# A change to a kernel

A Trainium2 kernel in raw Bass. Each change is traced through the code before it is run; then its result is given, and at the end why.

## The inputs

From the reference program:

~~~python
kernel_name = 'mk_prb_d1_jaxref_r4_c64dc7'
_drawn_inputs = setup_inputs
def setup_inputs(seed: int=0):
    np.random.seed(seed)
    _w = jnp.asarray
    def _L0_attn_setup():
        import jax, jax.numpy as jnp
        import numpy as np
        DIM = 256
        EPS = 1e-05
        def _layernorm(x, w, b):
            mu = jnp.mean(x, axis=-1, keepdims=True)
            var = jnp.mean(jnp.square(x - mu), axis=-1, keepdims=True)
            return (x - mu) * jax.lax.rsqrt(var + EPS) * w + b
        key = jax.random.key(seed)
        ks = jax.random.split(key, 7)
        C = DIM
        x = jax.random.normal(ks[0], (4, 1024, C), dtype=jnp.float32)
        norm_w = jnp.ones((C,), dtype=jnp.float32)
        norm_b = jnp.zeros((C,), dtype=jnp.float32)
        s = 1.0 / np.sqrt(C)
        qkv_w = jax.random.uniform(ks[1], (3 * C, C), dtype=jnp.float32, minval=-s, maxval=s)
        qkv_b = jax.random.uniform(ks[2], (3 * C,), dtype=jnp.float32, minval=-s, maxval=s)
        proj_w = jax.random.uniform(ks[3], (C, C), dtype=jnp.float32, minval=-s, maxval=s)
        proj_b = jax.random.uniform(ks[4], (C,), dtype=jnp.float32, minval=-s, maxval=s)
        return {'x': x, 'norm_w': norm_w, 'norm_b': norm_b, 'qkv_w': qkv_w, 'qkv_b': qkv_b, 'proj_w': proj_w, 'proj_b': proj_b}
    _L0_attn_in = _L0_attn_setup()
    def _L0_ffn_setup():
        import jax, jax.numpy as jnp
        import numpy as np
        B, S, D, H, E = (8, 512, 256, 1024, 16)
        key = jax.random.key(seed)
        ks = jax.random.split(key, 4)
        sd = 1.0 / np.sqrt(D).astype(np.float32)
        sh = 1.0 / np.sqrt(H).astype(np.float32)
        return {'x': jax.random.normal(ks[0], (B, S, D), jnp.float32), 'Wg': jax.random.normal(ks[1], (D, E), jnp.float32) * sd, 'bg': jnp.zeros((E,), jnp.float32), 'W1': jax.random.normal(ks[2], (E, D, H), jnp.float32) * sd, 'b1': jnp.zeros((E, H), jnp.float32), 'W2': jax.random.normal(ks[3], (E, H, D), jnp.float32) * sh, 'b2': jnp.zeros((E, D), jnp.float32)}
    _L0_ffn_in = _L0_ffn_setup()
    _d = {'L0_attn_x': _L0_attn_in['x'], 'L0_attn_norm_w': _L0_attn_in['norm_w'], 'L0_attn_norm_b': _L0_attn_in['norm_b'], 'L0_attn_qkv_w': _L0_attn_in['qkv_w'], 'L0_attn_qkv_b': _L0_attn_in['qkv_b'], 'L0_attn_proj_w': _L0_attn_in['proj_w'], 'L0_attn_proj_b': _L0_attn_in['proj_b'], 'L0_ffn_Wg': _L0_ffn_in['Wg'], 'L0_ffn_bg': _L0_ffn_in['bg'], 'L0_ffn_W1': _L0_ffn_in['W1'], 'L0_ffn_b1': _L0_ffn_in['b1'], 'L0_ffn_W2': _L0_ffn_in['W2'], 'L0_ffn_b2': _L0_ffn_in['b2']}
    _x0 = _d['L0_attn_x']
    _d['L0_attn_x'] = jax.random.normal(jax.random.fold_in(jax.random.key(seed), 1), (4, 2048, 256), dtype=_x0.dtype)
    del _x0
    return _d
def setup_inputs(seed=0):
    import zlib
    import numpy as np
    out = dict(_drawn_inputs(seed))
    spreads = {'L0_attn_norm_w': (1.0, 0.2),
     'L0_attn_norm_b': (0.0, 0.1),
     'L0_ffn_bg': (0.0, 0.8),
     'L0_ffn_b1': (0.0, 0.8),
     'L0_ffn_b2': (0.0, 2.0)}
    factors = {'L0_attn_proj_b': 50.537, 'L0_ffn_Wg': 6.164, 'L0_ffn_W1': 7.359, 'L0_ffn_W2': 6.08}
    for name, (base, spread) in spreads.items():
        noise = np.random.default_rng([zlib.crc32(name.encode()), seed]).standard_normal(out[name].shape)
        drawn = base * np.exp(spread * noise) if base else spread * noise
        out[name] = jnp.asarray(drawn.astype(out[name].dtype))
    for name, factor in factors.items():
        out[name] = (out[name] * factor).astype(out[name].dtype)
    return out
~~~

## The kernel

This version passes the check below. Parts that the changes do not touch are left out, as marked.

~~~python
from contextlib import ExitStack
import concourse.bass as bass
from concourse import mybir
from concourse.alu_op_type import AluOpType as ALU
ACT = mybir.ActivationFunctionType
F32 = mybir.dt.float32
F32R = mybir.dt.float32r
U32 = mybir.dt.uint32
AX = mybir.AxisListType.X
P = 128
NB = 4
T = 2048
C = 256
KC = C // P
J = T // P
PAIRS = J // 2
E = 16
H = 1024
HC = H // P
NTOK = NB * T
CAP = -(-NTOK // E)
S = CAP // P
EPS = 1e-5
# ... lines 24 to 29 stand in the diff
    xrows = x.rearrange("b t c -> (b t) c")
    orows = out.rearrange("b t c -> (b t) c")
    xb = x.rearrange("b (p j) c -> b p j c", j=J)
    ob = out.rearrange("b (p j) c -> b p j c", j=J)
    with ExitStack() as ctx:
        def sb(name, shape, dt=F32, stack=None):
            return (stack or ctx).enter_context(nc.sbuf_tensor(name, shape, dt))
        def sem(name):
            return ctx.enter_context(nc.semaphore(name))
        def two(name, shape, dt=F32, stack=None):
            return [sb(f"{name}{q}", shape, dt, stack) for q in range(2)]
        bank = [ctx.enter_context(nc.psum_tensor(f"bank{n}", [P, 512], F32)) for n in range(8)]
        tr_ps, g_ps, lg_ps, o_ps = bank[0:2], bank[2:4], bank[4:6], bank[6:8]
        h_ps, y_ps, xt_ps = bank[0:4], bank[4:6], bank[6:8]
        ident = sb("ident", [P, P])
        tri = sb("tri", [P, P])
        ones = sb("ones", [P, P])
# ... lines 47 to 51 left out
        wp = sb("wp", [P, KC, C])
        wpT = sb("wpT", [P, KC, C])
# ... lines 54 to 57 left out
        bp = sb("bp", [P, C])
        AT = sb("AT", [P, KC, C + 1])
        Acol = sb("Acol", [P, KC])
        Alast = sb("Alast", [P, 1])
        Bm = sb("Bm", [P, KC, C])
# ... lines 63 to 75 stand in the diff
        stds = two("stds", [P, 2, J])
        var2 = two("var2", [P, 2, J])
# ... lines 78 to 85 stand in the diff
        key = sb("key", [P, J, E])
        onehot = sb("onehot", [P, E, J])
# ... lines 88 to 91 left out
        dst = two("dst", [P, J], U32)
        meta = two("meta", [P, J, META])
# ... lines 94 to 98 left out
        ids = sb("ids", [P, E * S], U32)
        idx_x = two("idx_x", [P, S], U32)
# ... lines 101 to 124 stand in the diff
        consts_made = sem("consts_made")
        attn_w_loaded = sem("attn_w_loaded")
        router_w_loaded = sem("router_w_loaded")
        x_loaded = [[sem(f"x_loaded{q}{h}") for h in range(2)] for q in range(2)]
        table_zeroed = sem("table_zeroed")
# ... lines 130 to 132 left out
        w_hi_ready = sem("w_hi_ready")
        w_lo_ready = sem("w_lo_ready")
# ... lines 135 to 147 stand in the diff
        exp_ready = sem("exp_ready")
        count_ready = sem("count_ready")
        prefix_done = sem("prefix_done")
        chain_done = sem("chain_done")
        chain_saved = sem("chain_saved")
        meta_ready = sem("meta_ready")
        meta_scattered = [sem(f"meta_scattered{q}") for q in range(2)]
        o_done = sem("o_done")
        o_summed = sem("o_summed")
        o_stored = [sem(f"o_stored{q}") for q in range(2)]
# ... lines 158 to 160 left out
        gate_passed = sem("gate_passed")
# ... lines 162 to 174 left out
        def weight_piece(q, n):
# ... lines 176 to 178 left out
            return w2[:, ks, :], w2_hi[q][:, ks, :], w2_lo[q][:, ks, :]
        block = ctx.enter_context(nc.Block())
        @block.sync
        def _(sp):
# ... lines 183 to 190 stand in the diff
            sp.dma_start(nw[:], norm_w.rearrange("(a c) -> a c", a=1).to_broadcast([P, C])).then_inc(attn_w_loaded, 16)
            sp.dma_start(nb_[:], norm_b.rearrange("(a c) -> a c", a=1).to_broadcast([P, C])).then_inc(attn_w_loaded, 16)
            with nc.allow_non_contiguous_dma(reason="768 bias values, one by one on their partitions"):
# ... lines 194 to 199 stand in the diff
            sp.dma_start(table.rearrange("(p r) m -> p (r m)", p=P), zeros[:]).then_inc(table_zeroed, 16)
            def load_weights(e):
                sp.dma_start(w1[:], W1[bass.ds(e, 1)].rearrange("a (k p) h -> p (a k) h", p=P)).then_inc(w1_loaded, 16)
                sp.dma_start(w2[:], W2[bass.ds(e, 1)].rearrange("a (k p) c -> p (a k) c", p=P)).then_inc(w2_loaded, 16)
            def load_bias(e, q):
                sp.dma_start(b2b[q][:], b2[bass.ds(e, 1)].to_broadcast([P, C])).then_inc(b2_loaded[q], 16)
            load_weights(0)
            load_bias(0, 0)
            load_bias(1, 1)
            for b in range(NB):
# ... lines 210 to 216 stand in the diff
                    load_x(b + 2)
            sp.wait_ge(w_lo_ready, PIECES)
            load_weights(1)
            with sp.Fori(1, E // 2) as i:
                for q in range(2):
                    sp.wait_ge(w_lo_ready, PIECES * 2 * i + PIECES * q)
                    load_weights(2 * i + q)
                    sp.wait_ge(res_ready, 2 * i - 1 + q)
                    load_bias(2 * i + q, q)
            for q in range(2):
                sp.wait_ge(res_stored[q], E // 2 * S * 16)
        @block.gpsimd
        def _(pool):
# ... lines 230 to 237 stand in the diff
                           allow_small_or_imprecise_dtypes=True).then_inc(consts_made, 1)
            pool.wait_ge(consts_made, 7)
            nc.gpsimd.affine_select(out=ident[:], in_=ones[:], compare_op=ALU.is_equal, fill=0.0, base=0,
                                    pattern=[[-1, P]], channel_multiplier=1).then_inc(consts_made, 1)
# ... lines 242 to 255 stand in the diff
            slots = rec[:].rearrange("p (n m) -> p n m", m=META)
            nc.gpsimd.tensor_scalar(idf[:, 0, :], slots[:, :, 0], 0.0, SKIP, ALU.is_equal, ALU.mult).then_inc(ids_ready, 1)
            nc.gpsimd.tensor_scalar(idf[:, 1, :], slots[:, :, 0], 1.0, None, ALU.subtract).then_inc(ids_ready, 1)
            pool.wait_ge(ids_ready, 2)
            nc.gpsimd.tensor_tensor(idf[:, 2, :], idf[:, 0, :], idf[:, 1, :], ALU.add).then_inc(ids_ready, 1)
            pool.wait_ge(ids_ready, 3)
# ... lines 262 to 273 stand in the diff
                wait_for(idx_copied, base + copied[0], gates)
            def gather_x(e, q, base=0, gates=0):
                take_index(idx_x[q], e, base, gates)
                for s in range(S):
                    nc.gpsimd.indirect_dma_start(
                        out=xg[q][:, s, :], out_offset=None, in_=xrows,
                        in_offset=bass.IndirectOffsetOnAxis(ap=idx_x[q][:, s:s + 1], axis=0),
                        bounds_check=NTOK - 1, oob_is_err=False).then_inc(xg_loaded[q], 16)
# ... lines 282 to 318 left out
        def _(pe):
# ... lines 320 to 333 left out
            for mc in range(KC):
                for oc in range(KC):
                    mm(bank[4][:, mc:mc + 1], wqkv[:, oc, mc * P:(mc + 1) * P], wqkv[:, KC + oc, C:C + 1],
                       start=(oc == 0), stop=(oc == KC - 1))
# ... lines 338 to 344 stand in the diff
                       start=(oc == 0), stop=(oc == KC - 1))
            for oc in range(KC):
# ... lines 347 to 382 stand in the diff
                           start=(k == 0), stop=(k == KC - 1))
                for k in range(KC):
                    last = mm(pb[:, 0:C], G[:, k, C:C + 1].to_broadcast([P, P]), Bm[:, k, :],
# ... lines 386 to 392 stand in the diff
                           start=(k == 0), stop=(k == KC - 1))
                for k in range(KC):
                    last = mm(pb[:, 0:C], AT[:, k, C:C + 1].to_broadcast([P, P]), Tm[:, k, :],
                              start=(k == 0), stop=(k == KC - 1))
# ... lines 397 to 439 stand in the diff
            def xn_transposes(e, q):
                pe.wait_ge(xn_ready, e + 1)
                for c in range(KC):
                    for s in range(S):
                        last = nc.tensor.transpose(xt_ps[c][:, s * P:(s + 1) * P],
                                                   xn[q][:, s, c * P:(c + 1) * P], ident[:])
# ... lines 446 to 452 stand in the diff
                        pe.wait_ge(h_hi_ready, HC * e + n - 3)
                    cols = slice(n * P, (n + 1) * P)
                    for c in range(KC):
                        mm(h_ps[n % 4][:], w1_hi[q][:, c, cols], xnT_hi[:, c, :], start=(c == 0), stop=False)
                        mm(h_ps[n % 4][:], w1_hi[q][:, c, cols], xnT_lo[:, c, :], start=False, stop=False)
                        last = mm(h_ps[n % 4][:], w1_lo[q][:, c, cols], xnT_hi[:, c, :], start=False, stop=(c == KC - 1))
# ... lines 459 to 464 stand in the diff
                    rows = slice(s * P, (s + 1) * P)
                    y = y_ps[s // 2][:, s % 2 * C:(s % 2 + 1) * C]
                    for n in range(HC):
                        if s == 0:
                            pe.wait_ge(h_lo_ready, HC * e + n + 3)
                        mm(y, hT_hi[:, n, rows], w2_hi[q][:, n, :], start=(n == 0), stop=False)
                        mm(y, hT_hi[:, n, rows], w2_lo[q][:, n, :], start=False, stop=False)
                        last = mm(y, hT_lo[:, n, rows], w2_hi[q][:, n, :], start=False, stop=(n == HC - 1))
                    if s % 2 == 1:
                        last.then_inc(y_done, 1)
            pe.wait_ge(o_summed, NB * PAIRS)
            xn_transposes(0, 0)
            with pe.Fori(0, E // 2 - 1) as i:
                expert(i, 0)
                expert(i, 1)
            expert(E // 2 - 1, 0)
# ... lines 481 to 506 stand in the diff
            act.dma_start(rec[:].rearrange("p (e m) -> p e m", e=E),
                          table.rearrange("(e p s) m -> p e (s m)", e=E, s=S)).then_inc(rec_loaded, 16)
            def round_weights(e, q, pieces):
                for n in pieces:
# ... lines 511 to 513 left out
                    nc.scalar.activation(hi, raw, ACT.Copy).then_inc(w_hi_ready, 1)
            def round_xnT(e):
                for c in range(KC):
                    act.wait_ge(xt_done, 2 * e + c + 1)
                    nc.scalar.activation(xnT_hi[:, c, :], xt_ps[c][:], ACT.Copy).then_inc(xnT_hi_ready, 1)
            def hidden(e):
                for n in range(HC):
                    act.wait_ge(h_done, HC * e + n + 1)
                    act.wait_ge(h_lo_ready, HC * e + n + 1)
# ... lines 523 to 528 stand in the diff
                act.wait_ge(o_stored[q], NB // 2 * 32)
            with act.Fori(0, E // 2 - 1) as i:
# ... lines 531 to 539 left out
        def _(dve):
# ... lines 541 to 543 left out
            def link(op):
                op.then_inc(dve_chain, 1)
                at[0] += 1
                dve.wait_ge(dve_chain, start[0] + at[0])
            dve.wait_ge(attn_w_loaded, 96)
            for o in range(6):
                link(v.tensor_tensor_reduce(L[:].rearrange("p j e -> p (j e)"), wqkv[:, o, 0:C], nb_[:], 1.0, 0.0,
                                            ALU.mult, ALU.add, dots[:, o:o + 1]))
            v.tensor_tensor(wqkv[:, :, 0:C], wqkv[:, :, 0:C], nw[:].rearrange("p (a c) -> p a c", a=1).to_broadcast([P, 6, C]),
                            ALU.mult)
# ... lines 554 to 603 stand in the diff
                return ap.rearrange("p (a e) -> p a e", a=1).to_broadcast([P, J, E])
            def route_1(b, q):
                dve.wait_ge(logits_done, b + 1)
                link(v.tensor_tensor(key[:], lg_ps[q][:, 0:J * E].rearrange("p (j e) -> p j e", e=E), over_e(s2[q][:]), ALU.mult))
                link(v.tensor_tensor(L[:], key[:], over_j(bgb[:]), ALU.add))
                link(v.tensor_reduce(r1[:, 0, :], L[:], AX, ALU.max))
                v.tensor_tensor(D[:], L[:], over_e(r1[:, 0, :]), ALU.subtract).then_inc(shifted_ready, 1)
# ... lines 611 to 619 left out
            def route_2(b, q):
# ... lines 621 to 628 left out
                v.tensor_copy(meta[q][:, :, 1], mean[q][:])
                v.tensor_copy(meta[q][:, :, 2], rstd[q][:, 0, :])
                dve.wait_ge(exp_ready, b + 1)
# ... lines 632 to 696 stand in the diff
            v.memset(s1[:, 6, :], 0.0).then_inc(y_free, 2)
            v.memset(s1[:, 7, :], 0.0).then_inc(h_lo_ready, 2)
            def record(e, s, m):
                return rec[:, bass.ds((e * S + s) * META + m, 1)]
            def normalise_rows(i, q, e):
                dve.wait_ge(xg_loaded[q], 16 * S * (i + 1))
                for s in range(S):
                    last = v.tensor_scalar(xn[q][:, s, :], xg[q][:, s, :], record(e, s, 1), record(e, s, 2),
# ... lines 705 to 708 left out
            def low_weights(e, q, pieces):
                for n in pieces:
                    raw, hi, lo = weight_piece(q, n)
                    dve.wait_ge(w_hi_ready, PIECES * e + n + 1)
                    low(lo, raw, hi).then_inc(w_lo_ready, 1)
# ... lines 714 to 720 left out
            def expert(i, q, last_one=False):
# ... lines 722 to 730 left out
                for s in range(S):
                    last = v.scalar_tensor_tensor(res[q][:, s, :], b2b[q][:], record(e, s, 3), res[q][:, s, :],
# ... lines 733 to 736 left out
                for s in range(S):
                    if s % 2 == 0:
                        dve.wait_ge(y_done, 2 * e + s // 2 + 1)
                    last = v.scalar_tensor_tensor(res[q][:, s, :], y_ps[s // 2][:, s % 2 * C:(s % 2 + 1) * C],
                                                  record(e, s, 3), res[q][:, s, :], ALU.mult, ALU.add)
                    if s == 1:
                        last.then_inc(y_free, 1)
# ... lines 744 to 752 stand in the diff
            at[0] = 0
            with dve.Fori(0, E // 2 - 1) as i:
# ... lines 755 to 764 left out
def kernel(**inputs):
# ... lines 766 to 770 left out
    for name in _INS:
        a = np.ascontiguousarray(inputs[name])
        arrays[f"in_{name}"] = a
        args.append(nc.dram_tensor(f"in_{name}", a.shape, mybir.dt.from_np(a.dtype), kind="ExternalInput").ap())
# ... lines 775 to 778 left out
~~~

## The check

Each version is built for the chip and then run in the instruction-level simulator with its race detector on. The run must end, and the outputs must be finite and agree with the reference within bounds. A version can fail by a data race, a semaphore race, a deadlock, NaN or inf, wrong values, a read of memory that it has not written, or a refusal by the build. The simulator fills memory that was never written with NaN and refuses most reads of bytes that still belong to an earlier tile.

## Change 1, to the kernel above

~~~diff
--- before.py
+++ after.py
@@ -24,6 +24,7 @@
 ZW = C + 2
 SKIP = 2.0 * NTOK
 PIECES = 4
+HALVES = (slice(0, J // 2), slice(J // 2, J))
 META = 4
 def program(nc, x, norm_w, norm_b, qkv_w, qkv_b, proj_w, proj_b, Wg, bg, W1, b1, W2, b2, out):
     table = nc.dram_tensor("slot_records", (E * CAP, META), F32).ap()
@@ -63,13 +64,17 @@
         Blast = sb("Blast", [P, C])
         Bsum = sb("Bsum", [P, C])
         wg = sb("wg", [P, KC, E])
+        wg_hi = sb("wg_hi", [P, KC, E], F32R)
+        wg_lo = sb("wg_lo", [P, KC, E], F32R)
         bgb = sb("bgb", [P, E])
         b1rows = sb("b1rows", [P, P])
         b1T = sb("b1T", [P, E * HC])
         G = sb("G", [P, KC, C + 1])
         Tm = sb("Tm", [P, KC, C])
         Tlast = sb("Tlast", [P, C])
-        M = two("M", [P, KC, C])
+        M = wp
+        M_hi = two("M_hi", [P, KC, C], F32R)
+        M_lo = two("M_lo", [P, KC, C], F32R)
         cb = two("cb", [P, C])
         st = sb("st", [P, J, 6])
         s1 = sb("s1", [P, 8, J])
@@ -78,8 +83,7 @@
         mean = two("mean", [P, J])
         rstd = two("rstd", [P, 2, J])
         s2 = two("s2", [P, J])
-        rp1 = two("rp1", [P, J])
-        nmr = two("nmr", [P, J])
+        back = two("back", [P, J])
         L = sb("L", [P, J, E])
         D = sb("D", [P, J, E])
         Ex = sb("Ex", [P, J, E])
@@ -101,24 +105,25 @@
         idx_o = two("idx_o", [P, S], U32)
         gate = sb("gate", [P, 2])
         xg = two("xg", [P, S, C])
-        w1_hi = [sb("w1_hi0", [P, KC, H], F32R)]
-        w1_lo = [sb("w1_lo0", [P, KC, H], F32R)]
-        w2_hi = [sb("w2_hi0", [P, HC, C], F32R)]
-        w2_lo = [sb("w2_lo0", [P, HC, C], F32R)]
         early = ctx.enter_context(ExitStack())
-        xs = two("xs", [P, J, C], stack=early)
-        z = two("z", [P, J, ZW], stack=early)
-        zT = two("zT", [P, KC, T], stack=early)
-        osb = [t[:, :, 0:C] for t in z]
+        z_hi = sb("z_hi", [P, J, ZW], F32R, early)
+        z_lo = sb("z_lo", [P, J, ZW], F32R, early)
+        xz = two("xz", [P, J, C], stack=early)
+        zT = two("zT", [P, 2, KC, T], F32R, early)
         early.close()
+        w1_hi, w1_lo, w2_hi, w2_lo = [], [], [], []
+        def split_weights(q):
+            w1_hi.append(sb(f"w1_hi{q}", [P, KC, H], F32R))
+            w1_lo.append(sb(f"w1_lo{q}", [P, KC, H], F32R))
+            w2_hi.append(sb(f"w2_hi{q}", [P, HC, C], F32R))
+            w2_lo.append(sb(f"w2_lo{q}", [P, HC, C], F32R))
+        split_weights(0)
+        sb("pad", [P, 2 * J * (ZW - C)])
+        split_weights(1)
         xn = two("xn", [P, S, C])
         xnT_hi = sb("xnT_hi", [P, KC, CAP], F32R)
         xnT_lo = sb("xnT_lo", [P, KC, CAP], F32R)
         hT_hi = sb("hT_hi", [P, HC, CAP], F32R)
-        w1_hi.append(sb("w1_hi1", [P, KC, H], F32R))
-        w1_lo.append(sb("w1_lo1", [P, KC, H], F32R))
-        w2_hi.append(sb("w2_hi1", [P, HC, C], F32R))
-        w2_lo.append(sb("w2_lo1", [P, HC, C], F32R))
         res = two("res", [P, S, C])
         relu = two("relu", [P, CAP])
         hT_lo = sb("hT_lo", [P, HC, CAP], F32R)
@@ -135,13 +140,16 @@
         b1_loaded = sem("b1_loaded")
         setup_pe = sem("setup_pe")
         setup_dve = sem("setup_dve")
+        setup_act = sem("setup_act")
         dve_chain = sem("dve_chain")
         var_ready = sem("var_ready")
         std_ready = sem("std_ready")
         z_ready = sem("z_ready")
+        z_hi_ready = sem("z_hi_ready")
+        z_lo_ready = sem("z_lo_ready")
+        z_used = sem("z_used")
         tr_done = sem("tr_done")
         zT_ready = sem("zT_ready")
-        g_done = sem("g_done")
         g_saved = sem("g_saved")
         logits_done = sem("logits_done")
         shifted_ready = sem("shifted_ready")
@@ -183,8 +191,7 @@
             def load_x(b):
                 for h in range(2):
                     js = slice(h * J // 2, (h + 1) * J // 2)
-                    sp.dma_start(xs[b % 2][:, js, :], xb[b, :, js, :]).then_inc(x_loaded[b % 2][h], 16)
-            load_x(0)
+                    sp.dma_start(xz[b % 2][:, js, :], xb[b, :, js, :]).then_inc(x_loaded[b % 2][h], 16)
             sp.dma_start(wg[:], Wg.rearrange("(k p) e -> p k e", p=P)).then_inc(router_w_loaded, 16)
             sp.dma_start(bgb[:], bg.rearrange("(a e) -> a e", a=1).to_broadcast([P, E])).then_inc(router_w_loaded, 16)
             sp.dma_start(wqkv[:, :, 0:C], qkv_w.rearrange("(k p) c -> p k c", p=P)).then_inc(attn_w_loaded, 16)
@@ -194,6 +201,7 @@
                 sp.dma_start(qkvb[:], qkv_b.rearrange("(k p) -> p k", p=P)).then_inc(attn_w_loaded, 16)
             sp.dma_start(wp[:], proj_w.rearrange("(k p) c -> p k c", p=P)).then_inc(attn_w_loaded, 16)
             sp.dma_start(bp[:], proj_b.rearrange("(a c) -> a c", a=1).to_broadcast([P, C])).then_inc(attn_w_loaded, 16)
+            load_x(0)
             sp.dma_start(b1rows[:], b1.rearrange("e (k p) -> (e k) p", p=P)).then_inc(b1_loaded, 16)
             load_x(1)
             sp.wait_ge(consts_made, 1)
@@ -210,7 +218,7 @@
                 for h in range(2):
                     sp.wait_ge(o_summed, PAIRS * b + PAIRS // 2 * (h + 1))
                     js = slice(h * J // 2, (h + 1) * J // 2)
-                    sp.dma_start(ob[b, :, js, :], osb[b % 2][:, js, :]).then_inc(o_stored[b % 2], 16)
+                    sp.dma_start(ob[b, :, js, :], xz[b % 2][:, js, :]).then_inc(o_stored[b % 2], 16)
                 if b + 2 < NB:
                     sp.wait_ge(o_stored[b % 2], 32 * (b // 2 + 1))
                     sp.wait_ge(meta_scattered[b % 2], 16 * J * (b // 2 + 1))
@@ -230,8 +238,8 @@
             nc.gpsimd.memset(zeros[:], 0.0).then_inc(consts_made, 1)
             nc.gpsimd.memset(ones[:], 1.0).then_inc(consts_made, 1)
             nc.gpsimd.memset(scan_mask[:], 1.0).then_inc(consts_made, 1)
-            nc.gpsimd.memset(z[0][:, :, C:ZW], 1.0).then_inc(consts_made, 1)
-            nc.gpsimd.memset(z[1][:, :, C:ZW], 1.0).then_inc(consts_made, 1)
+            nc.gpsimd.memset(z_hi[:, :, C:ZW].bitcast(F32), 1.0).then_inc(consts_made, 1)
+            nc.gpsimd.memset(z_lo[:, :, C:ZW].bitcast(F32), 0.0).then_inc(consts_made, 1)
             nc.gpsimd.iota(rev[:], pattern=[[-1, E]], base=E, channel_multiplier=0,
                            allow_small_or_imprecise_dtypes=True).then_inc(consts_made, 1)
             nc.gpsimd.iota(token1[:], pattern=[[T, NB], [1, J]], base=1, channel_multiplier=J,
@@ -242,14 +250,32 @@
             nc.gpsimd.affine_select(out=tri[:], in_=ones[:], compare_op=ALU.is_gt, fill=0.0, base=0,
                                     pattern=[[1, P]], channel_multiplier=-1).then_inc(consts_made, 1)
             nc.gpsimd.memset(scan_mask[:, :, 0:1], 0.0).then_inc(consts_made, 1)
-            pool.wait_ge(table_zeroed, 16)
-            for b in range(NB):
-                pool.wait_ge(meta_ready, b + 1)
+            passed = [0]
+            def wait_for(semaphore, value, gates=0):
+                pool.wait_ge(gate_passed, gates + passed[0])
+                pool.wait_ge(semaphore, value)
+                nc.gpsimd.tensor_tensor(gate[:], ones[:, 0:2], ones[:, 0:2], ALU.add).then_inc(gate_passed, 1)
+                passed[0] += 1
+            def low_z(b, q):
+                for k in range(PAIRS):
+                    js = slice(2 * k, 2 * k + 2)
+                    pool.wait_ge(z_hi_ready, PAIRS * b + k + 1)
+                    nc.gpsimd.tensor_tensor(z_lo[:, js, 0:C], xz[q][:, js, :], z_hi[:, js, 0:C].bitcast(F32),
+                                            ALU.subtract).then_inc(z_lo_ready, 1)
+            def scatter_records(b, q, gates):
+                wait_for(meta_ready, b + 1, gates)
                 for j in range(J):
                     nc.gpsimd.indirect_dma_start(
-                        out=table, out_offset=bass.IndirectOffsetOnAxis(ap=dst[b % 2][:, j:j + 1], axis=0),
-                        in_=meta[b % 2][:, j, :], in_offset=None, bounds_check=E * CAP - 1,
-                        oob_is_err=False).then_inc(meta_scattered[b % 2], 16)
+                        out=table, out_offset=bass.IndirectOffsetOnAxis(ap=dst[q][:, j:j + 1], axis=0),
+                        in_=meta[q][:, j, :], in_offset=None, bounds_check=E * CAP - 1,
+                        oob_is_err=False).then_inc(meta_scattered[q], 16)
+            pool.wait_ge(table_zeroed, 16)
+            with pool.Fori(0, NB // 2) as i:
+                low_z(2 * i, 0)
+                low_z(2 * i + 1, 1)
+                scatter_records(2 * i, 0, 2 * i)
+                scatter_records(2 * i + 1, 1, 2 * i)
+            passed[0] = NB
             for q in range(2):
                 nc.gpsimd.memset(xg[q][:], 0.0).then_inc(idx_copied, 1)
             pool.wait_ge(rec_loaded, 16)
@@ -262,12 +288,6 @@
             nc.gpsimd.tensor_copy(ids[:], idf[:, 2, :]).then_inc(ids_ready, 1)
             pool.wait_ge(ids_ready, 4)
             copied = [2]
-            passed = [0]
-            def wait_for(semaphore, value, gates=0):
-                pool.wait_ge(gate_passed, gates + passed[0])
-                pool.wait_ge(semaphore, value)
-                nc.gpsimd.tensor_tensor(gate[:], ones[:, 0:2], ones[:, 0:2], ALU.add).then_inc(gate_passed, 1)
-                passed[0] += 1
             def take_index(to, e, base, gates):
                 copied[0] += 1
                 nc.gpsimd.tensor_copy(to[:], ids[:, bass.ds(e * S, S)]).then_inc(idx_copied, 1)
@@ -338,7 +358,7 @@
             for oc in range(KC):
                 mm(bank[4][:, KC:KC + 1], wqkv[:, oc, C:C + 1].to_broadcast([P, P]), wqkv[:, KC + oc, C:C + 1],
                    start=(oc == 0), stop=(oc == KC - 1))
-            pe.wait_ge(setup_dve, 2)
+            pe.wait_ge(setup_act, 2)
             for kc in range(KC):
                 for oc in range(KC):
                     mm(bank[5][:, kc * C:(kc + 1) * C], wqkv[:, 2 * KC + oc, kc * P:(kc + 1) * P], wpT[:, oc, :],
@@ -347,36 +367,42 @@
                 last = mm(bank[6][:, 0:C], wqkv[:, 2 * KC + oc, C:C + 1].to_broadcast([P, P]), wpT[:, oc, :],
                           start=(oc == 0), stop=(oc == KC - 1))
             last.then_inc(setup_pe, 1)
-            pe.wait_ge(setup_dve, 3)
-            pe.wait_ge(router_w_loaded, 32)
-            def transposes(q, k):
-                for u in range(2):
+            pe.wait_ge(setup_act, 9)
+            pe.wait_ge(setup_dve, 2)
+            def transposes(j):
+                for h, part in enumerate((z_hi, z_lo)):
                     for c in range(KC):
-                        last = nc.tensor.transpose(tr_ps[k % 2][:, (c * 2 + u) * P:(c * 2 + u + 1) * P],
-                                                   z[q][:, 2 * k + u, c * P:(c + 1) * P], ident[:])
+                        last = nc.tensor.transpose(tr_ps[j % 2][:, (h * KC + c) * P:(h * KC + c + 1) * P],
+                                                   part[:, j, c * P:(c + 1) * P].bitcast(F32), ident[:])
                 last.then_inc(tr_done, 1)
-            def gram(q, k):
-                for u in range(2):
-                    j = 2 * k + u
-                    for c in range(KC):
-                        last = mm(g_ps[c][:, 0:C + 1], z[q][:, j, c * P:(c + 1) * P], z[q][:, j, 0:C + 1],
-                                  start=(j == 0), stop=(j == J - 1))
-                if k == PAIRS - 1:
-                    last.then_inc(g_done, 1)
-            def logits(q, k):
-                for u in range(2):
-                    j = 2 * k + u
-                    for c in range(KC):
-                        last = mm(lg_ps[q][:, j * E:(j + 1) * E], zT[q][:, c, j * P:(j + 1) * P], wg[:, c, :],
-                                  start=(c == 0), stop=(c == KC - 1))
-                if k == PAIRS - 1:
+            def gram(j):
+                for c in range(KC):
+                    cols = slice(c * P, (c + 1) * P)
+                    right = slice(c * P, ZW)
+                    g = g_ps[c][:, right]
+                    mm(g, z_hi[:, j, cols], z_hi[:, j, right], start=(j == 0), stop=False)
+                    mm(g, z_hi[:, j, cols], z_lo[:, j, right], start=False, stop=False)
+                    last = mm(g, z_lo[:, j, cols], z_hi[:, j, right], start=False, stop=(j == J - 1))
+                if j % 2 == 1:
+                    last.then_inc(z_used, 1)
+            def logits(q, j):
+                tok = slice(j * P, (j + 1) * P)
+                lg = lg_ps[q][:, j * E:(j + 1) * E]
+                for c in range(KC):
+                    mm(lg, zT[q][:, 0, c, tok], wg_hi[:, c, :], start=(c == 0), stop=False)
+                    mm(lg, zT[q][:, 0, c, tok], wg_lo[:, c, :], start=False, stop=False)
+                    last = mm(lg, zT[q][:, 1, c, tok], wg_hi[:, c, :], start=False, stop=(c == KC - 1))
+                if j == J - 1:
                     last.then_inc(logits_done, 1)
             def prefix(q, b):
                 pe.wait_ge(count_ready, b + 1)
                 mm(lg_ps[q][:, J * E:J * E + E], tri[:], count[:, :, J - 1], start=True, stop=False)
                 mm(lg_ps[q][:, J * E:J * E + E], ones[:], total[q][:], start=False, stop=True).then_inc(prefix_done, 1)
+            def chain_g(pb, b):
+                pe.wait_ge(g_saved, b + 2)
+                nc.tensor.transpose(pb[:, C:C + P], G[:, 0, P:C], ident[:]).then_inc(chain_done, 1)
             def chain_t(pa, pb, b):
-                pe.wait_ge(g_saved, b + 2)
+                pe.wait_ge(chain_saved, 3 * b + 1)
                 for c in range(KC):
                     for k in range(KC):
                         mm(pa[:, c * C:(c + 1) * C], G[:, k, c * P:(c + 1) * P], Bm[:, k, :],
@@ -386,7 +412,7 @@
                               start=(k == 0), stop=(k == KC - 1))
                 last.then_inc(chain_done, 1)
             def chain_m(pa, pb, b):
-                pe.wait_ge(chain_saved, 2 * b + 1)
+                pe.wait_ge(chain_saved, 3 * b + 2)
                 for c in range(KC):
                     for k in range(KC):
                         mm(pa[:, c * C:(c + 1) * C], AT[:, k, c * P:(c + 1) * P], Tm[:, k, :],
@@ -397,43 +423,51 @@
                 last.then_inc(chain_done, 1)
             def out_pair(q, k):
                 for u in range(2):
-                    j = 2 * k + u
+                    tok = slice((2 * k + u) * P, (2 * k + u + 1) * P)
+                    o = o_ps[k % 2][:, u * C:(u + 1) * C]
                     for c in range(KC):
-                        last = mm(o_ps[k % 2][:, u * C:(u + 1) * C], zT[q][:, c, j * P:(j + 1) * P], M[q][:, c, :],
-                                  start=(c == 0), stop=(c == KC - 1))
+                        mm(o, zT[q][:, 0, c, tok], M_hi[q][:, c, :], start=(c == 0), stop=False)
+                        mm(o, zT[q][:, 0, c, tok], M_lo[q][:, c, :], start=False, stop=False)
+                        last = mm(o, zT[q][:, 1, c, tok], M_hi[q][:, c, :], start=False, stop=(c == KC - 1))
                 last.then_inc(o_done, 1)
             with pe.Fori(0, NB // 2) as i:
                 for q in range(2):
                     b = 2 * i + q
-                    pe.wait_ge(z_ready, PAIRS * b + 1)
-                    transposes(q, 0)
-                    for k in range(PAIRS):
-                        if k + 1 < PAIRS:
-                            pe.wait_ge(z_ready, PAIRS * b + k + 2)
-                            transposes(q, k + 1)
-                        if k == 0:
+                    pe.wait_ge(z_lo_ready, PAIRS * b + 1)
+                    transposes(0)
+                    for j in range(J):
+                        if j + 1 < J:
+                            if j % 2 == 1:
+                                pe.wait_ge(z_lo_ready, PAIRS * b + (j + 1) // 2 + 1)
+                            transposes(j + 1)
+                        if j == 0:
                             pe.wait_ge(g_saved, b + 1)
-                        gram(q, k)
-                        pe.wait_ge(zT_ready, PAIRS * b + k + 1)
-                        logits(q, k)
-                        if q == 1 and k == 1:
-                            chain_t(o_ps[0], o_ps[1], 2 * i)
-                        if q == 1 and k == 3:
-                            prefix(0, 2 * i)
-                        if q == 1 and k == 4:
-                            chain_m(o_ps[0], o_ps[1], 2 * i)
-                pe.wait_ge(chain_saved, 4 * i + 2)
+                        gram(j)
+                        pe.wait_ge(zT_ready, J * b + j + 1)
+                        logits(q, j)
+                        if q == 1:
+                            if j == 1:
+                                chain_g(o_ps[1], 2 * i)
+                            if j == 3:
+                                chain_t(o_ps[0], o_ps[1], 2 * i)
+                            if j == 7:
+                                prefix(0, 2 * i)
+                            if j == 10:
+                                chain_m(o_ps[0], o_ps[1], 2 * i)
+                pe.wait_ge(chain_saved, 6 * i + 3)
                 for k in range(PAIRS):
                     if k >= 2:
                         pe.wait_ge(o_summed, PAIRS * 2 * i + k - 1)
                     out_pair(0, k)
                     if k == 0:
+                        chain_g(tr_ps[1], 2 * i + 1)
+                    if k == 1:
                         chain_t(tr_ps[0], tr_ps[1], 2 * i + 1)
                     if k == 2:
                         prefix(1, 2 * i + 1)
-                    if k == 3:
+                    if k == 4:
                         chain_m(tr_ps[0], tr_ps[1], 2 * i + 1)
-                pe.wait_ge(chain_saved, 4 * i + 4)
+                pe.wait_ge(chain_saved, 6 * i + 6)
                 for k in range(PAIRS):
                     pe.wait_ge(o_summed, PAIRS * (2 * i + 1) + k - 1)
                     out_pair(1, k)
@@ -446,7 +480,7 @@
                     last.then_inc(xt_done, 1)
             def expert(i, q, last_one=False):
                 e = 2 * i + q
-                pe.wait_ge(w_lo_ready, PIECES * (e + 1))
+                pe.wait_ge(w_lo_ready, PIECES * e + PIECES // 2)
                 pe.wait_ge(xnT_lo_ready, 2 * e + 2)
                 for n in range(HC):
                     if n >= 4:
@@ -459,6 +493,7 @@
                     last.then_inc(h_done, 1)
                 if not last_one:
                     xn_transposes(e + 1, 1 - q)
+                pe.wait_ge(w_lo_ready, PIECES * e + PIECES)
                 for s in range(S):
                     if s % 2 == 0:
                         pe.wait_ge(y_free, 2 * e + s // 2 + 1)
@@ -481,26 +516,49 @@
             expert(E // 2 - 1, 1, last_one=True)
         @block.scalar
         def _(act):
-            def roots(q, b):
-                act.wait_ge(var_ready, b + 1)
-                nc.scalar.activation(stds[q][:], var2[q][:], ACT.Sqrt).then_inc(std_ready, 1)
-            def save_zT(q, b, k):
-                act.wait_ge(tr_done, PAIRS * b + k + 1)
-                nc.scalar.activation(zT[q][:, :, 2 * k * P:(2 * k + 2) * P],
-                                     tr_ps[k % 2][:].rearrange("p (c t) -> p c t", c=KC), ACT.Copy).then_inc(zT_ready, 1)
+            act.wait_ge(setup_pe, 1)
+            nc.scalar.activation(wpT[:].rearrange("p a c -> p (a c)"), bank[0][:], ACT.Copy).then_inc(setup_act, 1)
+            nc.scalar.activation(b1T[:], bank[1][:, 0:P], ACT.Copy).then_inc(setup_act, 1)
+            act.wait_ge(setup_pe, 2)
+            scale = float(C) ** -0.5
+            for kc in range(KC):
+                nc.scalar.activation(AT[:, kc, :], bank[2 + kc][:, 0:C + 1], ACT.Copy, scale=scale).then_inc(setup_act, 1)
+            nc.scalar.activation(Acol[:], bank[4][:, 0:KC], ACT.Copy, scale=scale).then_inc(setup_act, 1)
+            nc.scalar.activation(Alast[:], bank[4][:, KC:KC + 1], ACT.Copy, scale=scale).then_inc(setup_act, 1)
+            nc.scalar.activation(Bsum[:], bank[6][:, 0:C], ACT.Copy, scale=float(T)).then_inc(setup_act, 1)
+            nc.scalar.activation(Blast[:], bank[6][:, 0:C], ACT.Copy).then_inc(setup_act, 1)
+            nc.scalar.activation(Bm[:].rearrange("p k c -> p (k c)"), bank[5][:], ACT.Copy).then_inc(setup_act, 1)
+            def roots(q, n, js):
+                act.wait_ge(var_ready, n)
+                nc.scalar.activation(stds[q][:, :, js], var2[q][:, :, js], ACT.Sqrt).then_inc(std_ready, 1)
+            def round_z(q, b, k):
+                act.wait_ge(z_used, PAIRS * b + k + 1)
+                act.wait_ge(z_ready, PAIRS * b + k + 1)
+                nc.scalar.activation(z_hi[:, 2 * k:2 * k + 2, 0:C], xz[q][:, 2 * k:2 * k + 2, :],
+                                     ACT.Copy).then_inc(z_hi_ready, 1)
+            def save_zT(q, b, j):
+                act.wait_ge(tr_done, J * b + j + 1)
+                nc.scalar.activation(zT[q][:, :, :, j * P:(j + 1) * P],
+                                     tr_ps[j % 2][:].rearrange("p (h c t) -> p h c t", h=2, c=KC), ACT.Copy).then_inc(zT_ready, 1)
             def exps(b):
                 act.wait_ge(shifted_ready, b + 1)
                 nc.scalar.activation(Ex[:], D[:], ACT.Exp).then_inc(exp_ready, 1)
             with act.Fori(0, NB // 2) as i:
-                roots(0, 2 * i)
-                for k in range(PAIRS):
-                    if k == 3:
-                        roots(1, 2 * i + 1)
-                    save_zT(0, 2 * i, k)
-                for k in range(PAIRS):
-                    save_zT(1, 2 * i + 1, k)
-                    if k == 2:
-                        exps(2 * i)
+                roots(0, 3 * i + 1, HALVES[0])
+                roots(0, 3 * i + 2, HALVES[1])
+                for q in range(2):
+                    b = 2 * i + q
+                    round_z(q, b, 0)
+                    round_z(q, b, 1)
+                    for k in range(PAIRS):
+                        if q == 0 and k == 3:
+                            roots(1, 3 * i + 3, slice(0, J))
+                        if q == 1 and k == 3:
+                            exps(2 * i)
+                        save_zT(q, b, 2 * k)
+                        save_zT(q, b, 2 * k + 1)
+                        if k + 2 < PAIRS:
+                            round_z(q, b, k + 2)
                 exps(2 * i + 1)
             for q in range(2):
                 act.wait_ge(meta_scattered[q], NB // 2 * J * 16)
@@ -523,6 +581,7 @@
                     bias = b1T[:, bass.ds(e * HC + n, 1)]
                     nc.scalar.activation(relu[n % 2][:], h_ps[n % 4][:], ACT.Relu, bias=bias)
                     nc.scalar.activation(hT_hi[:, n, :], h_ps[n % 4][:], ACT.Relu, bias=bias).then_inc(h_hi_ready, 1)
+            act.wait_ge(z_used, PAIRS * (NB + 1))
             round_weights(0, 0, range(PIECES))
             round_xnT(0)
             for q in range(2):
@@ -554,50 +613,39 @@
             link(v.memset(wqkv[:, :, C:ZW], 0.0))
             v.memset(total[0][:], 0.0)
             v.tensor_tensor(wqkv[:, :, C], dots[:], qkvb[:], ALU.add).then_inc(setup_dve, 1)
-            dve.wait_ge(setup_pe, 1)
-            link(v.tensor_copy(wpT[:].rearrange("p a c -> p (a c)"), bank[0][:]))
-            v.tensor_copy(b1T[:], bank[1][:, 0:P]).then_inc(setup_dve, 1)
-            dve.wait_ge(setup_pe, 2)
-            scale = float(C) ** -0.5
-            for kc in range(KC):
-                v.tensor_scalar(AT[:, kc, :], bank[2 + kc][:, 0:C + 1], scale, None, ALU.mult)
-            v.tensor_scalar(Acol[:], bank[4][:, 0:KC], scale, None, ALU.mult)
-            v.tensor_scalar(Alast[:], bank[4][:, KC:KC + 1], scale, None, ALU.mult)
-            v.tensor_scalar(Bsum[:], bank[6][:, 0:C], float(T), None, ALU.mult)
-            v.tensor_copy(Blast[:], bank[6][:, 0:C])
-            link(v.tensor_copy(Bm[:].rearrange("p k c -> p (k c)"), bank[5][:]))
+            dve.wait_ge(router_w_loaded, 32)
+            link(v.tensor_copy(wg_hi[:], wg[:]))
+            v.tensor_tensor(wg_lo[:], wg[:], wg_hi[:].bitcast(F32), ALU.subtract).then_inc(setup_dve, 1)
+            v.memset(s1[:, 6, :], 0.0).then_inc(g_saved, 1)
+            v.memset(s1[:, 7, :], 0.0).then_inc(z_used, PAIRS)
             dve.wait_ge(consts_made, 10)
-            dve.wait_ge(router_w_loaded, 32)
-            v.memset(s1[:, 7, :], 0.0).then_inc(setup_dve, 1)
-            v.memset(s1[:, 6, :], 0.0).then_inc(g_saved, 1)
-            def stats(i, q):
-                for j in range(J):
-                    if j % (J // 2) == 0:
-                        dve.wait_ge(x_loaded[q][j // (J // 2)], 16 * i + 16)
-                    last = v.bn_stats(st[:, j, :], xs[q][:, j, :])
+            def stats(i, q, h):
+                dve.wait_ge(x_loaded[q][h], 16 * i + 16)
+                for j in range(h * J // 2, (h + 1) * J // 2):
+                    last = v.bn_stats(st[:, j, :], xz[q][:, j, :])
                 link(last)
-                me, mo, ve, vo = st[:, :, 1], st[:, :, 4], st[:, :, 2], st[:, :, 5]
-                v.tensor_tensor(s1[:, 0, :], me, mo, ALU.add)
-                v.tensor_tensor(s1[:, 1, :], me, mo, ALU.subtract)
-                link(v.tensor_tensor(s1[:, 2, :], ve, vo, ALU.add))
-                v.tensor_scalar(mean[q][:], s1[:, 0, :], 0.5, None, ALU.mult)
-                v.tensor_tensor(s1[:, 3, :], s1[:, 1, :], s1[:, 1, :], ALU.mult)
-                link(v.tensor_scalar(s1[:, 4, :], s1[:, 2, :], 1.0 / C, None, ALU.mult))
-                link(v.scalar_tensor_tensor(s1[:, 5, :], s1[:, 3, :], 0.25, s1[:, 4, :], ALU.mult, ALU.add))
-                link(v.tensor_scalar(var2[q][:, 0, :], s1[:, 5, :], EPS, None, ALU.add))
-                v.scalar_tensor_tensor(var2[q][:, 1, :], var2[q][:, 0, :], EPS, s1[:, 5, :],
+            def variances(q, js):
+                me, mo, ve, vo = st[:, js, 1], st[:, js, 4], st[:, js, 2], st[:, js, 5]
+                v.tensor_tensor(s1[:, 0, js], me, mo, ALU.add)
+                v.tensor_tensor(s1[:, 1, js], me, mo, ALU.subtract)
+                link(v.tensor_tensor(s1[:, 2, js], ve, vo, ALU.add))
+                v.tensor_scalar(mean[q][:, js], s1[:, 0, js], 0.5, None, ALU.mult)
+                v.tensor_tensor(s1[:, 3, js], s1[:, 1, js], s1[:, 1, js], ALU.mult)
+                link(v.tensor_scalar(s1[:, 4, js], s1[:, 2, js], 1.0 / C, None, ALU.mult))
+                link(v.scalar_tensor_tensor(s1[:, 5, js], s1[:, 3, js], 0.25, s1[:, 4, js], ALU.mult, ALU.add))
+                link(v.tensor_scalar(var2[q][:, 0, js], s1[:, 5, js], EPS, None, ALU.add))
+                v.scalar_tensor_tensor(var2[q][:, 1, js], var2[q][:, 0, js], EPS, s1[:, 5, js],
                                        ALU.mult, ALU.add).then_inc(var_ready, 1)
-            def normalise(b, q):
-                dve.wait_ge(std_ready, b + 1)
-                link(v.reciprocal(rstd[q][:], stds[q][:]))
-                for k in range(PAIRS):
-                    for j in (2 * k, 2 * k + 1):
-                        last = v.tensor_scalar(z[q][:, j, 0:C], xs[q][:, j, :], mean[q][:, j:j + 1],
-                                               rstd[q][:, 1, j:j + 1], ALU.subtract, ALU.mult)
-                    last.then_inc(z_ready, 1)
-                v.tensor_tensor(s2[q][:], stds[q][:, 1, :], rstd[q][:, 0, :], ALU.mult)
-                v.tensor_scalar(rp1[q][:], rstd[q][:, 0, :], 1.0, None, ALU.add)
-                link(v.scalar_tensor_tensor(nmr[q][:], mean[q][:], -1.0, rstd[q][:, 0, :], ALU.mult, ALU.mult))
+            def normalise(q, n, js):
+                dve.wait_ge(std_ready, n)
+                link(v.reciprocal(rstd[q][:, :, js], stds[q][:, :, js]))
+                for j in range(js.start, js.stop):
+                    last = v.tensor_scalar(xz[q][:, j, :], xz[q][:, j, :], mean[q][:, j:j + 1],
+                                           rstd[q][:, 1, j:j + 1], ALU.subtract, ALU.mult)
+                    if j % 2 == 1:
+                        last.then_inc(z_ready, 1)
+                link(v.tensor_tensor(s2[q][:, js], stds[q][:, 1, js], rstd[q][:, 0, js], ALU.mult))
+                link(v.tensor_tensor(back[q][:, js], stds[q][:, 1, js], s2[q][:, js], ALU.add))
             def over_e(ap):
                 return ap.rearrange("p (j a) -> p j a", a=1).to_broadcast([P, J, E])
             def over_j(ap):
@@ -632,65 +680,78 @@
                 link(v.tensor_reduce(r1[:, 6, :], Ex[:], AX, ALU.add))
                 v.reciprocal(meta[q][:, :, 3], r1[:, 6, :]).then_inc(meta_ready, 1)
             def save_gram(b):
-                dve.wait_ge(g_done, b + 1)
+                dve.wait_ge(z_used, PAIRS * b + 2 * PAIRS)
                 v.tensor_copy(G[:, 0, :], g_ps[0][:, 0:C + 1])
-                v.tensor_copy(G[:, 1, :], g_ps[1][:, 0:C + 1]).then_inc(g_saved, 1)
-                dve.wait_ge(g_saved, b + 2)
+                v.tensor_copy(G[:, 1, P:C + 1], g_ps[1][:, P:C + 1]).then_inc(g_saved, 1)
+            def save_mirror(pb, b):
+                dve.wait_ge(chain_done, 3 * b + 1)
+                v.tensor_copy(G[:, 1, 0:P], pb[:, C:C + P]).then_inc(chain_saved, 1)
             def save_t(pa, pb, b):
-                dve.wait_ge(chain_done, 2 * b + 1)
+                dve.wait_ge(chain_done, 3 * b + 2)
                 v.scalar_tensor_tensor(Tlast[:], pb[:, 0:C], 1.0, Bsum[:], ALU.mult, ALU.add)
                 for c in range(KC):
                     last = v.scalar_tensor_tensor(Tm[:, c, :], Blast[:], G[:, c, C:C + 1], pa[:, c * C:(c + 1) * C],
                                                   ALU.mult, ALU.add)
                 last.then_inc(chain_saved, 1)
-                dve.wait_ge(chain_saved, 2 * b + 1)
+                dve.wait_ge(chain_saved, 3 * b + 2)
             def save_m(pa, pb, b, q):
-                dve.wait_ge(chain_done, 2 * b + 2)
-                for c in range(KC):
-                    v.scalar_tensor_tensor(M[q][:, c, :], Tlast[:], Acol[:, c:c + 1], pa[:, c * C:(c + 1) * C],
+                dve.wait_ge(chain_done, 3 * b + 3)
+                for c in range(KC):
+                    v.scalar_tensor_tensor(M[:, c, :], Tlast[:], Acol[:, c:c + 1], pa[:, c * C:(c + 1) * C],
                                            ALU.mult, ALU.add)
                 link(v.scalar_tensor_tensor(cb[q][:], Tlast[:], Alast[:, 0:1], pb[:, 0:C], ALU.mult, ALU.add))
-                v.tensor_tensor(cb[q][:], cb[q][:], bp[:], ALU.add).then_inc(chain_saved, 1)
-                dve.wait_ge(chain_saved, 2 * b + 2)
-            def sum_pair(i, b, q, k):
+                v.tensor_tensor(cb[q][:], cb[q][:], bp[:], ALU.add)
+                link(v.tensor_copy(M_hi[q][:], M[:]))
+                v.tensor_tensor(M_lo[q][:], M[:], M_hi[q][:].bitcast(F32), ALU.subtract).then_inc(chain_saved, 1)
+                dve.wait_ge(chain_saved, 3 * b + 3)
+            def sum_pair(b, q, k):
                 for u in range(2):
                     j = 2 * k + u
-                    last = v.scalar_tensor_tensor(osb[q][:, j, :], xs[q][:, j, :], rp1[q][:, j:j + 1], cb[q][:],
+                    last = v.scalar_tensor_tensor(xz[q][:, j, :], xz[q][:, j, :], back[q][:, j:j + 1], cb[q][:],
                                                   ALU.mult, ALU.add)
                 link(last)
                 dve.wait_ge(o_done, PAIRS * b + k + 1)
                 for u in range(2):
                     j = 2 * k + u
-                    last = v.scalar_tensor_tensor(osb[q][:, j, :], o_ps[k % 2][:, u * C:(u + 1) * C], nmr[q][:, j:j + 1],
-                                                  osb[q][:, j, :], ALU.add, ALU.add)
+                    last = v.scalar_tensor_tensor(xz[q][:, j, :], o_ps[k % 2][:, u * C:(u + 1) * C], mean[q][:, j:j + 1],
+                                                  xz[q][:, j, :], ALU.add, ALU.add)
                 last.then_inc(o_summed, 1)
-            BODY = 56
+            BODY = 69
             before = at[0]
             at[0] = 0
             with dve.Fori(0, NB // 2) as i:
                 start[0] = i * BODY + before
-                stats(i, 0)
-                normalise(2 * i, 0)
-                stats(i, 1)
-                normalise(2 * i + 1, 1)
+                stats(i, 0, 0)
+                variances(0, HALVES[0])
+                stats(i, 0, 1)
+                normalise(0, 3 * i + 1, HALVES[0])
+                variances(0, HALVES[1])
+                normalise(0, 3 * i + 2, HALVES[1])
+                stats(i, 1, 0)
+                stats(i, 1, 1)
+                variances(1, slice(0, J))
+                normalise(1, 3 * i + 3, slice(0, J))
                 save_gram(2 * i)
+                save_mirror(o_ps[1], 2 * i)
                 route_1(2 * i, 0)
                 save_t(o_ps[0], o_ps[1], 2 * i)
                 route_2(2 * i, 0)
                 save_m(o_ps[0], o_ps[1], 2 * i, 0)
                 save_gram(2 * i + 1)
-                sum_pair(i, 2 * i, 0, 0)
+                sum_pair(2 * i, 0, 0)
+                save_mirror(tr_ps[1], 2 * i + 1)
                 route_1(2 * i + 1, 1)
+                sum_pair(2 * i, 0, 1)
                 save_t(tr_ps[0], tr_ps[1], 2 * i + 1)
-                for k in (1, 2):
-                    sum_pair(i, 2 * i, 0, k)
+                sum_pair(2 * i, 0, 2)
                 route_2(2 * i + 1, 1)
-                sum_pair(i, 2 * i, 0, 3)
+                sum_pair(2 * i, 0, 3)
+                sum_pair(2 * i, 0, 4)
                 save_m(tr_ps[0], tr_ps[1], 2 * i + 1, 1)
-                for k in range(4, PAIRS):
-                    sum_pair(i, 2 * i, 0, k)
+                for k in range(5, PAIRS):
+                    sum_pair(2 * i, 0, k)
                 for k in range(PAIRS):
-                    sum_pair(i, 2 * i + 1, 1, k)
+                    sum_pair(2 * i + 1, 1, k)
             assert at[0] == BODY, at[0]
             start[0] = before + (NB // 2) * BODY
             at[0] = 0
@@ -744,9 +805,10 @@
                 last.then_inc(y_free, 1)
                 dve.wait_ge(y_free, 2 * e + 4)
                 v.memset(s1[:, 6, :], 0.0).then_inc(res_ready, 1)
-            low_weights(0, 0, range(PIECES))
             normalise_rows(0, 0, 0)
+            low_weights(0, 0, range(0, PIECES // 2))
             low_xnT(0)
+            low_weights(0, 0, range(PIECES // 2, PIECES))
             for q in range(2):
                 dve.wait_ge(o_stored[q], NB // 2 * 32)
             base = start[0] + at[0]
~~~

### Trace

1. The hunks in order.
- HALVES is added. wg_hi, wg_lo, M_hi and M_lo appear, and `M = wp`. `rp1` and `nmr` become `back`.
- The overlay is rebuilt: z_hi, z_lo, xz and zT, against two weight sets, `pad`, xn and the rest.
- Semaphores setup_act, z_hi_ready, z_lo_ready and z_used are new; g_done goes.
- SP: xs becomes xz, and load_x(0) moves later.
- Pool: memsets of the z tails, low_z, a looped scatter, and wait_for moved up with passed = NB.
- PE: transposes per j, three-product gram, logits and output, plus chain_g. The expert's w_lo_ready wait is split.
- ACT: setup copies, halved roots, round_z, save_zT per j.
- DVE: halved statistics, in-place normalise, save_mirror, BODY = 69, and a new order before the experts.

2. Space. z_hi and z_lo take 16·258·4 = 16512 B each, xz 2·16384, zT 2·32768: 131328 in all. The old region was 32768 of weights plus 33024 + 32768 + 32768 of early tiles, also 131328. The new late tiles take 32768 + 256 + 32768 + 32768 + 28672 = 127232, so the top does not move.
Outside it, M_hi and M_lo (8192) replace M's two tiles (4096), wg_hi and wg_lo add 256, and `back` saves 128: net 4224 B. Some declarations are left out. Sizes inferred from their uses bring everything outside the overlay to about 79.5 KB, hence about 210.9 KB against about 212,800 B usable. It seems to fit with about 2 KB spare, but this is not proved.

3. Do the overlays line up? Weight set 0 plus pad is 33024 B, exactly z_hi plus z_lo. Set 1 is 32768 B, exactly both xz. xn, xnT_hi, xnT_lo and hT_hi fill zT[0]; res, relu and hT_lo lie in zT[1].
Set 0 is first written behind `act.wait_ge(z_used, PAIRS * (NB + 1))`, which is 40 = 8 from the memset plus 32 grams. DVE's low halves follow w_hi_ready. Set 1 follows the o_stored waits. The xn writes come after DVE waited for every o_done, and `pe.wait_ge(o_summed, NB * PAIRS)` precedes the PE part. No overlay is written early.

4. Setup. ACT increments setup_act for wpT, b1T, two AT, Acol, Alast, Bsum, Blast and Bm: 9. PE waits 2 before reading wpT and 9 before reusing banks 0 to 6. DVE reads Acol, Bsum and Blast only after chain_done, which PE raises after that wait. `setup_dve` reaches 2 with wg_lo, after router_w_loaded 32. Writing wp as M also follows chain_done, long after PE's setup reads.
DVE no longer orders consts_made 10 before PE's loop. Are the z tails written? They are among the seven Pool results waited for by `pool.wait_ge(consts_made, 7)`, and z_lo_ready comes later from Pool. `tri` is covered through count_ready, since DVE waits 10 first. PE's own wait for ident is left out, but ident was already needed for the setup transposes.

5. The z pipeline. The memset gives z_used 8. round_z for b=0, k=0 waits 1; PE cannot have incremented yet, as it needs z_lo_ready. For b=1, k=0 it waits 9, so pair 0 of batch 0's gram is done. For b=3, k=7 it waits 32 = 8 + 24, which is batch 2's last pair. PE transposes each pair before its gram, so both readers are finished.
Pool's low_z follows z_hi_ready, hence that same wait. Its three operands are in SBUF, and Pool may use them.
tr_ps: transposes(j+1) writes the bank of j−1, and the previous trip waited zT_ready J·b + j. At j=15 the wait is for 16(b+1), so the second batch of a trip starts with both banks empty; before the next trip the chains use these banks again, and PE's wait on chain_saved 6i+6 covers DVE's reads of them.

6. The two writers of z_used, DVE and PE: can a wait be met by the wrong ones? PE's first increment is caused through z_hi_ready by ACT having passed its first wait, which only the memset of 8 meets. After that the eight are always counted. `save_gram` waits 16 for b=0 and 40 for b=3, the completed batch exactly.

7. Gram and mirror. Block c=0 covers columns 0..257 and c=1 columns 128..257. hi tail 1 and lo tail 0 make column C equal sum(hi) + sum(lo). The missing G[:,1,0:128] is the transpose of G[:,0,128:256], which is what chain_g produces. Each bank holds one open group with start only at j=0; logits groups are opened and closed one after another.
chain_saved per batch is mirror, t, m: 3b+1, 3b+2, 3b+3. PE waits on exactly these, then 6i+3 and 6i+6. save_mirror, save_t and save_m wait chain_done 3b+1, 3b+2, 3b+3. The removed wait on g_saved is replaced by PE's wait on g_saved b+2 and then chain_done.

8. Deadlock, first trip. DVE needs roots n=1 and n=2, both first on ACT, and the third at k=3 of q=0, after work that needs only batch 0's z. For q=1, PE runs chain_g at j=1, DVE answers with save_mirror then route_1. ACT's exps before j=6 needs shifted_ready from route_1, which does not need j=6. chain_t at j=3, prefix at j=7 and chain_m at j=10 meet save_t, route_2 and save_m in that order.
Then save_gram(1), sum_pair 0, mirror, route_1, pair 1, save_t, pair 2, route_2, pairs 3 and 4, save_m. PE does out_pair 0, chain_g; 1, chain_t; 2, prefix; 3; 4, chain_m. Each out_pair k≥2 waits k−1 sums, all earlier on DVE. No cycle.
Pool does both low_z before the scatters. SP's load_x(2) needs batch 0's scatter, which needs route_2(0) and, ahead of it on Pool, both low_z. gate_passed waits are 0, 1, then 2, 3, and passed = 4 follows. The expert gates are left out.

9. In-place xz. normalise overwrites x after the linked stats. sum_pair overwrites z: has Pool finished reading? DVE passed save_gram(2i+1), whose gram followed z_lo_ready for both batches. load_x(b+2) follows o_stored. The next stats waits x_loaded.

10. Algebra. With s0 and s1 the two stds, z = (x−mean)/s1, so x = z·s1 + mean and (x−mean)/s0 = z·s2. `back` = s1 + s2, and the second instruction adds mean: equal to the old sum. hi/lo products drop only lo·lo.

11. BODY. The old 56 gives per batch 5 + 2 + 1 + 8 plus 12 for the routes. New: q=0 stats 2, variances 8, normalise 6; q=1 2 + 4 + 3; save_m 4; sums 16; routes 24. Total 69. The assert holds, and M_hi is linked before M_lo reads it.

12. Experts. DVE now normalises rows first; that waits only for xg. PE starts on two of four pieces and waits for four before w2. weight_piece is partly left out, but its visible return gives w2 as the final case. Nothing waits in a circle.

13. No fault was found on the printed lines. The riskiest new access is ACT's first write of w1_hi[0] over z_hi, closed by z_used 40. What remains is the tight space, unseen gate counts, and F32R tails filled through an F32 view, on which the Trainium skill does not say. The forecast is a pass.

Verdict before the run: it passes the check (chance of passing: 82 in 100).

### Result

The version passed the check.

## Why change 1 passed

A near version deadlocked:

~~~text
DeadlockException: Deadlock detected!
simulate(): machine quiescent with 8 timeline(s) still parked — deadlock:
  The program has branches, so an instruction said to be still to come may never run.
  Core 0: PE is stuck at I-643 (EventSemaphore, just after kernel.py:367): setup_act (Sem117) is 9 and must be >= 10. Everything found on this core that adds to it has run; ACT I-2381 (Activation, kernel.py:530) is the last in program order.
  Core 0: SP is stuck at I-72 (DMACopy, kernel.py:221): o_summed (Sem139) is 0 and must be >= 4. DVE I-3288 (TensorScalarPtr, kernel.py:716) would add 1, but comes 84 instructions after I-3136, where DVE is stuck; 15 more instructions would add to it.
[cut]
~~~

From that version to this one:

~~~diff
--- before.py
+++ after.py
@@ -368,5 +368,5 @@
                           start=(oc == 0), stop=(oc == KC - 1))
             last.then_inc(setup_pe, 1)
-            pe.wait_ge(setup_act, 10)
+            pe.wait_ge(setup_act, 9)
             pe.wait_ge(setup_dve, 2)
             def transposes(j):
~~~

The place where this could most easily have broken is the handover of setup work to ACT. PE waits `pe.wait_ge(setup_act, 9)` before its loop, and `setup_act` has exactly nine increments: `wpT`, `b1T`, two `AT` copies (KC = 2), `Acol`, `Alast`, `Bsum`, `Blast` and `Bm`. The wait is therefore reachable, and it can be met only when all nine copies out of banks 0 to 6 are done. That count lets PE reuse those banks for transposes, gram, logits and output.

The near version differs in that line alone, with 10. Its message gives the same count: "setup_act (Sem117) is 9 and must be >= 10", and everything found that adds to it has run. PE never enters its loop, so no transpose of z, gram or output is made. SP's wait on `o_summed`, at 0 of 4, follows from DVE being stuck. The printed part of the message does not say what DVE waits for.

The deciding rule, that a wait above the total of its increments never ends, comes from the code's count and the message. The other new counts also close: `z_used` ends at 8 + 32 = 40, and `chain_saved` rises by three per batch. The near version on a chip is not run.

The trace in hindsight. Step 4 decided it: its list of nine `setup_act` increments matches PE's wait, and the near version's "is 9" confirms it. Steps 5 to 8 close the other new waits; 16 and 40 for `save_gram`, 6i+3 and 6i+6 for the output, and 69 for BODY recount correctly. 

Step 2's outside total was inferred past left-out declarations; the pass settles that the build accepts the space. Steps 4, 8, 11 and 12 also lean on left-out lines: PE's early wait, the routes, the expert gates and `weight_piece`. The pass settles step 13's doubt about F32R tails for the build and simulator only.

To carry over. When setup copies move to another engine under a new semaphore, count every increment, loop trips included, against the wait: one too high hangs, and one too low could release banks still being read (not run).
